# One-hot construction in the edge-placement loop, with an index operand kept in PSUM

A Trainium2 kernel in raw Bass, reviewed for correctness before it was run.

## The reference

~~~python
import numpy as np
import jax
import jax.numpy as jnp
def _softmax(x, axis=-1):
    return jax.nn.softmax(x, axis=axis)
def _gelu(x):
    return jax.nn.gelu(x, approximate=True)
def _silu(x):
    return jax.nn.silu(x)
def _sigmoid(x):
    return jax.nn.sigmoid(x)
def _layernorm(x, axis=-1, eps=1e-05):
    m = jnp.mean(x, axis=axis, keepdims=True)
    v = jnp.var(x, axis=axis, keepdims=True)
    return (x - m) / jnp.sqrt(v + eps)
def _scatter_add(tgt, idx, src, axis=0):
    return tgt.at[idx].add(src)
def _segment_sum(src, seg, n):
    return jax.ops.segment_sum(src, seg, n)
kernel_name = 'mk_gps_d1_gnn_r8_4f2f99'
def setup_inputs(seed: int=0):
    np.random.seed(seed)
    _w = jnp.asarray
    def _rec_inputs():
        import jax
        import jax.numpy as jnp
        _gk = jax.random.key(seed)
        x = -0.0002117 + 1 * jax.random.normal(jax.random.fold_in(_gk, 1), (12500, 256), jnp.float32)
        src = jax.random.randint(jax.random.fold_in(_gk, 2), (200000,), 0, 12500, jnp.int32)
        dst = jax.random.randint(jax.random.fold_in(_gk, 3), (200000,), 0, 12500, jnp.int32)
        _o = jnp.argsort(dst, stable=True)
        src = src[_o]
        dst = dst[_o]
        edge_weight = jax.random.uniform(jax.random.fold_in(_gk, 12), (200000,), jnp.float32, 0.0, 1)
        return (x, src, dst, edge_weight)
    x, src, dst, edge_weight = _rec_inputs()
    def _L0_gnn_setup():
        import jax, jax.numpy as jnp
        import numpy as np
        N_NODES = 12500
        N_EDGES = 400000
        IN_F = 256
        OUT_F = 256
        key = jax.random.key(seed)
        k1, k2, k3, k4, k5, k6 = jax.random.split(key, 6)
        H = jax.random.normal(k1, (N_NODES, IN_F), dtype=jnp.float32)
        row = jax.random.randint(k2, (N_EDGES,), 0, N_NODES)
        col = jax.random.randint(k3, (N_EDGES,), 0, N_NODES)
        edge_index = jnp.stack([row, col], axis=0)
        edge_vals = jax.random.uniform(k4, (N_EDGES,), dtype=jnp.float32)
        stdv = 1.0 / np.sqrt(OUT_F)
        W = jax.random.uniform(k5, (IN_F, OUT_F), dtype=jnp.float32, minval=-stdv, maxval=stdv)
        b = jax.random.uniform(k6, (OUT_F,), dtype=jnp.float32, minval=-stdv, maxval=stdv)
        return {'H': H, 'edge_index': edge_index, 'edge_vals': edge_vals, 'W': W, 'b': b}
    _L0_gnn_all = _L0_gnn_setup()
    _L0_gnn_in = {k: v for k, v in _L0_gnn_all.items() if k in ('W', 'b')}
    del _L0_gnn_all
    def _L0_mix_setup():
        import jax, jax.numpy as jnp
        import numpy as np
        NUM_HEADS = 8
        key = jax.random.key(seed)
        ks = jax.random.split(key, 5)
        B, N, C = (8, 2048, 256)
        x = jax.random.normal(ks[0], (B, N, C), dtype=jnp.float32)
        Wq = jax.random.normal(ks[1], (C, C), dtype=jnp.float32) * 0.02
        Wkv = jax.random.normal(ks[2], (2 * C, C), dtype=jnp.float32) * 0.02
        Wproj = jax.random.normal(ks[3], (C, C), dtype=jnp.float32) * 0.02
        bproj = jnp.zeros((C,), dtype=jnp.float32)
        return {'x': x, 'Wq': Wq, 'Wkv': Wkv, 'Wproj': Wproj, 'bproj': bproj}
    _L0_mix_all = _L0_mix_setup()
    _L0_mix_in = {k: v for k, v in _L0_mix_all.items() if k in ('Wq', 'Wkv', 'Wproj', 'bproj')}
    del _L0_mix_all
    def _L0_ffn_setup():
        import jax, jax.numpy as jnp
        import numpy as np
        D_MODEL = 256
        EXPERT_DIM = 512
        NUM_EXPERTS = 8
        TOP_K = 2
        SEQ_LEN = 256
        BATCH = 2
        key = jax.random.key(seed)
        ks = jax.random.split(key, 8)
        s = 0.02
        x = jax.random.normal(ks[0], (SEQ_LEN, BATCH, D_MODEL), dtype=jnp.float32)
        Wg = jax.random.normal(ks[1], (D_MODEL, NUM_EXPERTS), dtype=jnp.float32) * s
        bg = jax.random.normal(ks[2], (NUM_EXPERTS,), dtype=jnp.float32) * s
        bias = jnp.zeros((NUM_EXPERTS,), dtype=jnp.float32)
        W1 = jax.random.normal(ks[3], (NUM_EXPERTS, D_MODEL, EXPERT_DIM), dtype=jnp.float32) * s
        b1 = jax.random.normal(ks[4], (NUM_EXPERTS, EXPERT_DIM), dtype=jnp.float32) * s
        W2 = jax.random.normal(ks[5], (NUM_EXPERTS, EXPERT_DIM, D_MODEL), dtype=jnp.float32) * s
        b2 = jax.random.normal(ks[6], (NUM_EXPERTS, D_MODEL), dtype=jnp.float32) * s
        return {'x': x, 'Wg': Wg, 'bg': bg, 'bias': bias, 'W1': W1, 'b1': b1, 'W2': W2, 'b2': b2}
    _L0_ffn_all = _L0_ffn_setup()
    _L0_ffn_in = {k: v for k, v in _L0_ffn_all.items() if k in ('Wg', 'bg', 'bias', 'W1', 'b1', 'W2', 'b2')}
    del _L0_ffn_all
    return {'x': x, 'src': src, 'dst': dst, 'edge_weight': edge_weight, 'L0_gnn_W': _L0_gnn_in['W'], 'L0_gnn_b': _L0_gnn_in['b'], 'L0_mix_Wq': _L0_mix_in['Wq'], 'L0_mix_Wkv': _L0_mix_in['Wkv'], 'L0_mix_Wproj': _L0_mix_in['Wproj'], 'L0_mix_bproj': _L0_mix_in['bproj'], 'L0_ffn_Wg': _L0_ffn_in['Wg'], 'L0_ffn_bg': _L0_ffn_in['bg'], 'L0_ffn_bias': _L0_ffn_in['bias'], 'L0_ffn_W1': _L0_ffn_in['W1'], 'L0_ffn_b1': _L0_ffn_in['b1'], 'L0_ffn_W2': _L0_ffn_in['W2'], 'L0_ffn_b2': _L0_ffn_in['b2']}
def reference(x, src, dst, edge_weight, L0_gnn_W, L0_gnn_b, L0_mix_Wq, L0_mix_Wkv, L0_mix_Wproj, L0_mix_bproj, L0_ffn_Wg, L0_ffn_bg, L0_ffn_bias, L0_ffn_W1, L0_ffn_b1, L0_ffn_W2, L0_ffn_b2):
    import jax
    import jax.numpy as jnp
    def _L0_gnn_ref(H, edge_index, edge_vals, W, b):
        import jax, jax.numpy as jnp
        import numpy as np
        N_NODES = 12500
        N_EDGES = 400000
        IN_F = 256
        OUT_F = 256
        HW = H @ W
        row, col = (edge_index[0], edge_index[1])
        msgs = edge_vals[:, None] * HW[col]
        AHW = jax.ops.segment_sum(msgs, row, num_segments=N_NODES)
        return AHW + b
    def _L0_mix_ref(x, Wq, Wkv, Wproj, bproj):
        import jax, jax.numpy as jnp
        import numpy as np
        NUM_HEADS = 8
        B, N, C = x.shape
        h = NUM_HEADS
        d = C // h
        q = jnp.einsum('bnc,oc->bno', x, Wq).reshape(B, N, h, d).transpose(0, 2, 1, 3)
        kv = jnp.einsum('bnc,oc->bno', x, Wkv).reshape(B, N, 2, h, d)
        k = kv[:, :, 0].transpose(0, 2, 1, 3)
        v = kv[:, :, 1].transpose(0, 2, 1, 3)
        q = jax.nn.elu(q) + 1.0
        k = jax.nn.elu(k) + 1.0
        k_sum = k.sum(axis=2)
        D_inv = 1.0 / jnp.maximum(jnp.einsum('bhnd,bhd->bhn', q, k_sum), 1e-06)
        context = jnp.einsum('bhnd,bhne->bhde', k, v)
        attn = jnp.einsum('bhnd,bhde->bhne', q, context) * D_inv[..., None]
        out = attn.transpose(0, 2, 1, 3).reshape(B, N, C)
        out = jnp.einsum('bnc,oc->bno', out, Wproj) + bproj
        return out
    def _L0_ffn_ref(x, Wg, bg, bias, W1, b1, W2, b2):
        import jax, jax.numpy as jnp
        import numpy as np
        D_MODEL = 256
        EXPERT_DIM = 512
        NUM_EXPERTS = 8
        TOP_K = 2
        SEQ_LEN = 256
        BATCH = 2
        x_flat = x.reshape(-1, D_MODEL)
        gate_logits = x_flat @ Wg + bg + bias
        topk_vals, topk_idx = jax.lax.top_k(gate_logits, TOP_K)
        topk_w = jax.nn.softmax(topk_vals, axis=-1)
        combine = (jax.nn.one_hot(topk_idx, NUM_EXPERTS, dtype=x.dtype) * topk_w[..., None]).sum(axis=1)
        h = jax.nn.relu(jnp.einsum('td,edh->teh', x_flat, W1) + b1)
        y = jnp.einsum('teh,ehd->ted', h, W2) + b2
        out = jnp.einsum('ted,te->td', y, combine)
        return out.reshape(x.shape)
    edge_index = jnp.stack([src, dst])
    xn = _layernorm(x, axis=-1)
    x = x + _L0_gnn_ref(xn, edge_index, edge_weight, L0_gnn_W, L0_gnn_b) + _L0_mix_ref(xn[None], L0_mix_Wq, L0_mix_Wkv, L0_mix_Wproj, L0_mix_bproj)[0]
    x = x + _L0_ffn_ref(_layernorm(x, axis=-1)[None], L0_ffn_Wg, L0_ffn_bg, L0_ffn_bias, L0_ffn_W1, L0_ffn_b1, L0_ffn_W2, L0_ffn_b2)[0]
    return x
_drawn_inputs = setup_inputs
def setup_inputs(seed=0):
    import zlib
    import numpy as np
    out = dict(_drawn_inputs(seed))
    spreads = {'L0_mix_bproj': (0.0, 0.1), 'L0_ffn_bias': (0.0, 0.288)}
    factors = {'L0_mix_Wq': 8.0,
     'L0_mix_Wkv': 8.0,
     'L0_mix_Wproj': 8.0,
     'L0_ffn_bg': 7.191,
     'L0_ffn_b1': 22.746,
     'L0_ffn_b2': 6.529}
    for name, (base, spread) in spreads.items():
        noise = np.random.default_rng([zlib.crc32(name.encode()), seed]).standard_normal(out[name].shape)
        drawn = base * np.exp(spread * noise) if base else spread * noise
        out[name] = jnp.asarray(drawn.astype(out[name].dtype))
    for name, factor in factors.items():
        out[name] = (out[name] * factor).astype(out[name].dtype)
    return out
~~~

## The kernel before

This version passed the check below.

Parts that the change does not touch are left out, as marked.

~~~python
from contextlib import ExitStack
from concourse.bass import DynSlice
class Steps:
    def __init__(self, eng, sem):
        self.eng, self.sem, self.base, self.count = eng, sem, 0, 0
    def done(self, instruction):
        instruction.then_inc(self.sem, 1)
        self.count += 1
    def settle(self):
        self.eng.wait_ge(self.sem, self.base + self.count)
    def mark(self):
        return self.base + self.count
    def reach(self, mark):
        self.eng.wait_ge(self.sem, mark)
def load_offsets(eng, name, row, first, count, top):
    registers = name if isinstance(name, list) else [eng.alloc_register(f"{name}{i}") for i in range(count)]
    eng.load(registers, row[0:1, first:first + count] if isinstance(first, int) else row[0:1, DynSlice(first, count)])
    return [eng.snap(r, min_val=0, max_val=top) for r in registers]
def gps_layer(nc, x, src, dst, edge_weight, gnn_W, gnn_b, mix_Wq, mix_Wkv, mix_Wproj, mix_bproj,
              ffn_Wg, ffn_bg, ffn_bias, ffn_W1, ffn_b1, ffn_W2, ffn_b2, out):
    import concourse.bass as bass
    from concourse import mybir
    F32, BF16, I32 = mybir.dt.float32, mybir.dt.bfloat16, mybir.dt.int32
    ALU, ACT, AX = mybir.AluOpType, mybir.ActivationFunctionType, mybir.AxisListType.X
    ds = bass.ds
    Offset = bass.IndirectOffsetOnAxis
    P = 128
    N, C = x.shape
    E = src.shape[0]
    KC = C // P
    NB = -(-N // P)
    LAST = N - (NB - 1) * P
    PAIRS = NB // 2
    HEADS, HD = 8, 32
    EXPERTS, _, HID = ffn_W1.shape
    KH = HID // P
    EPS = 1e-5
    NG = -(-E // P)
    GC = 21
    K = -(-NG // GC)
    NGP = K * GC
    SEG = -(-NG // P)
    NCOL = SEG * P
    FULL_SEG = NG // P
    TAIL = NG - FULL_SEG * P
    TAIL_FULL = (E - FULL_SEG * P * P) // P
    TAIL_REST = E - FULL_SEG * P * P - TAIL_FULL * P
    STEP = 3
    M = K // STEP
    GS = STEP * GC
    CG = GC * P
    R = 32
    G8 = 8
    PER = R // G8
    SLOTS = P * R
    PIECES = 4
    PAD = 1 << 14
    assert NB * 2 * (G8 - 1) + CG <= SLOTS and K % STEP == 0 and NCOL >= NGP and M % 5 == 0 and TAIL_REST
    SET, SETS, RING = 4, 4, 8
    TT = -(-((NG * P + NB * (P - 1)) // P) // SET) * SET
    RSEG = -(-TT // P)
    TC = RSEG * P
    LIST = 1 << (TC * P // G8 + SLOTS // G8 - 1).bit_length()
    PART_MAX = 4
    TSETS = TT // SET
    assert (TSETS // SETS + 1) * SETS * SET <= TC and TSETS % SETS
    TURNS_G = TSETS // SETS
    MIX_TURN = PAIRS + 2
    AHEAD_SETS = 5
    MIX_LAST = (MIX_TURN + PAIRS) // 2
    XG = 8
    XGROUPS = -(-NB // XG)
    assert MIX_TURN + 1 + PAIRS < TURNS_G and 2 * PAIRS == NB and MIX_TURN % 2 and RING == 2 * SETS
    TURN = 7
    TB = 2 * TURN
    TURNS = PAIRS // TURN
    TURNS_1 = TURNS * 3 // 7
    HALF_PAIRS = [TURNS_1 * TURN, (TURNS - TURNS_1) * TURN]
    HALF_BEGIN = [0, HALF_PAIRS[0]]
    NBX = 2 * max(HALF_PAIRS)
    CR = C + 4
    BT = C + KH + 4
    UX = [(4 * n * P + EXPERTS * (2 * P - 1)) // (2 * P) for n in HALF_PAIRS]
    UXS = sum(UX)
    GROUPS = UXS // 4
    UNIT_RING = 4
    ROUTED, AHEAD, SPREAD = 9, 6, 44
    BESIDE = 3
# ... lines 89 to 91 left out
    h_table = nc.dram_tensor("h_table", (NB * P, C), F32, kind="Internal").ap()
    xt_dram = nc.dram_tensor("xt_dram", (PAIRS, P, KC * 2 * P), F32, kind="Internal").ap()
    lists = nc.dram_tensor("lists", (G8 * LIST, G8 * PIECES), BF16, kind="Internal").ap()
    block_dram = nc.dram_tensor("block_dram", (NCOL * P,), BF16, kind="Internal").ap()
    xtile_dram = nc.dram_tensor("xtile_dram", (2, 2, P), I32, kind="Internal").ap()
    x_sorted = [nc.dram_tensor(f"x_sorted{i}", (UX[i] * 2 * P, CR), F32, kind="Internal").ap() for i in range(2)]
    with ExitStack() as whole:
        def sem(name):
            return whole.enter_context(nc.semaphore(name))
        def sb(name, shape, dtype, scope=whole):
            return scope.enter_context(nc.sbuf_tensor(name, shape, dtype))
# ... lines 103 to 115 left out
        block_g = sb("block_g", [P, NCOL, 2], BF16, sorting)
        counts = sb("counts", [P, K, GC, 2], F32, sorting)
        place_f = sb("place_f", [P, K, GC, 2], F32, sorting)
        place_i = sb("place_i", [P, K, GC, 2], I32, sorting)
        place_bf = sb("place_bf", [P, K, GC, 2, 2], BF16, sorting)
        run_n = sb("run_n", [P, 3, K], F32, sorting)
        run_i = sb("run_i", [P, 4, K], I32, sorting)
# ... lines 123 to 138 left out
        iota_b = sb("iota_b", [P, NB], BF16, sorting)
        iota_q = sb("iota_q", [P, P], BF16, sorting)
        row_no = sb("row_no", [P, 1], F32, sorting)
        pos_i = sb("pos_i", [P, 3, GS], I32, sorting)
# ... lines 143 to 165 left out
        hot_t = sb("hot_t", [P, STEP, CG], BF16, sorting)
        hot_q = sb("hot_q", [P, STEP, GC, P], BF16, sorting)
        hot_r = sb("hot_r", [P, GS, R], BF16, sorting)
        hot_w = sb("hot_w", [P, STEP, GC, R, 2], F32, sorting)
        from_q = sb("from_q", [P, STEP * PER, P + 2], BF16, sorting)
        sorting.close()
        acc = sb("acc", [P, NB, CR], F32)
        acc_flat = acc[:, :, :].rearrange("p b c -> p (b c)")
        LENT = NB // 7 - 3
# ... lines 175 to 245 left out
        bank = [whole.enter_context(nc.psum_tensor(f"bank{i}", [P, 512], F32)) for i in range(8)]
# ... lines 247 to 364 left out
        LISTED = [64 * len(range(i, K, 4)) for i in range(4)]
        PARTS = [(0, 1), (1, 5), (5, 9), (9, RSEG)]
# ... lines 367 to 376 left out
        BLANK = -(-UX[1] // M)
        N_BLANKS = 2 + 2 * -(-UX[1] // BLANK)
        def blank_units(eng, half, first, end):
            to = x_sorted[half].rearrange("(t j p) c -> j p t c", j=2, p=P)
            for j in range(2):
                eng.dma_start(to[j][:, first:end, :],
                              blank_rows[:, half, j, :].unsqueeze(1).to_broadcast([P, end - first, CR])).then_inc(s_blank, 16)
        STORED = [16 * len(range(i, PAIRS, 4)) for i in range(4)]
        N_SOURCE_LOADS, N_EDGE_LOADS = 3, 6
        TURNED = SEG + -(-SEG // 4)
        BANK_BATCHES = 512 // (2 * GS)
        @block.sync
        def _(sp):
# ... lines 390 to 399 left out
            def load_group(j):
                to = x_buf[:, j % 3 * 4:j % 3 * 4 + 4, :]
                if j < XGROUPS - 1:
                    sp.dma_start(to.rearrange("p g (u c) -> p (g u) c", u=2),
                                 x_full[:, XG * j:XG * (j + 1), :]).then_inc(s_x_group[j % 3], 16)
                else:
                    load_last_pair(sp, to[:, 0, :].rearrange("p (u c) -> p u c", u=2), s_x_group[j % 3])
            for j in range(3):
# ... lines 408 to 416 left out
            for h in range(G8):
                wide = lists[h * LIST:h * LIST + TC * P // G8, :].rearrange("(p t) c -> p (t c)", p=P)
                sp.dma_start(wide.rearrange("p (n c) -> p n c", c=2 * C),
                             zeros_list[:, 0:C].bitcast(BF16).unsqueeze(1).to_broadcast([P, TC * PIECES // (2 * C), 2 * C])).then_inc(s_zeroed, 16)
            blank_units(sp, 0, 0, UX[0])
            def bring_rows(c):
# ... lines 423 to 458 left out
            def bring_x(i, half):
                pair = i * 2 + (half - MIX_TURN - 1)
                if isinstance(pair, int) and pair == PAIRS - 1:
                    sp.wait_ge(s_mix, pair - 1)
                    load_last_pair(sp, x_in[:, half, :, :], s_x_in[half])
                else:
                    if pair >= 2:
                        sp.wait_ge(s_mix, pair - 1)
# ... lines 467 to 488 left out
            def keep(turn):
                first, end = turn * TB, turn * TB + TB
                if turn < TURNS - 1:
                    sp.dma_start(out[first * P:end * P, :].rearrange("(b p) c -> p b c", p=P),
                                 acc[:, first:end, 0:C]).then_inc(s_kept[turn], 16)
                else:
                    sp.dma_start(out[first * P:(NB - 1) * P, :].rearrange("(b p) c -> p b c", p=P),
                                 acc[:, first:NB - 1, 0:C]).then_inc(s_kept[turn], 16)
# ... lines 497 to 513 left out
            def load_experts(half):
                sp.dma_start(xtile_row[:, :, half * UX[0]:half * UX[0] + UX[half]],
                             xtile_dram[half, :, 0:UX[half]].unsqueeze(0)).then_inc(s_xtile_row[half], 16)
            sp.wait_ge(s_route_done, 1)
            store_experts(0)
# ... lines 519 to 544 left out
        def _(pool):
# ... lines 546 to 555 left out
            pool.iota(iota_b[:, :], [[1, NB]], base=0, channel_multiplier=0, allow_small_or_imprecise_dtypes=True)
            pool.iota(iota_q[:, :], [[1, P]], base=0, channel_multiplier=0, allow_small_or_imprecise_dtypes=True)
            pool.iota(row_no[:, :], [[1, 1]], base=0, channel_multiplier=1, allow_small_or_imprecise_dtypes=True)
            pool.iota(slot_group[:, :, :], [[0, STEP], [1, PER]], base=0, channel_multiplier=PER,
# ... lines 560 to 678 left out
            for turn in range(TURNS):
                pool.wait_ge(s_kept[turn], 32 if turn == TURNS - 1 else 16)
            sends, sent = 4 * HALF_PAIRS[1], 0
            for u in range(UX[0]):
# ... lines 683 to 698 left out
        def _(act):
            steps = Steps(act, s_act)
            for r in range(-(-SEG // 4)):
                n = min(4, SEG - 4 * r) * P
                act.wait_ge(s_block_psum, r + 1)
                act.activation(block_g[:, 4 * P * r:4 * P * r + n, :],
                               bank[7 - r % 2][:, 0:n].unsqueeze(2).to_broadcast([P, n, 2]), ACT.Copy).then_inc(s_block_g, 1)
            act.wait_ge(s_const, 3)
            def row_stats(j):
                first, n = XG * j, min(XG, NB - XG * j)
                act.wait_ge(s_x_group[j % 3], 16 * (j // 3 + 1) if j < XGROUPS - 1 else 16 * (j // 3 + 3))
                rows_of = x_buf[:, j % 3 * 4:j % 3 * 4 + 4, :].rearrange("p g (u c) -> p (g u) c", u=2)
                for i in range(n):
# ... lines 712 to 726 left out
            def load_pair(g):
# ... lines 728 to 731 left out
                if g < PAIRS - 1:
                    act.dma_start(pair_of(g % 4), x_pairs[g]).then_inc(s_x_pair[g % 4], 16)
                else:
                    load_last_pair(act, pair_of(g % 4), s_x_pair[g % 4])
            def store_xt(g):
# ... lines 737 to 750 left out
            for i in range(TURNED):
                act.wait_ge(s_turned, i + 1)
                ps = bank[7 - 2 * (i % 2)]
                if i < SEG:
                    act.activation(words_bf[:, i * P:(i + 1) * P, :], ps[:, :].rearrange("p (c t) -> p t c", c=PIECES),
                                   ACT.Copy).then_inc(s_turned_out, 1)
                else:
                    a = (i - SEG) * 4 * P
                    n = min(4 * P, NCOL - a)
                    act.activation(rank_g[:, a:a + n], ps[:, 0:n], ACT.Copy, scale=0.5).then_inc(s_turned_out, 1)
            act.wait_ge(s_row_scale, 1)
            def normalise(g):
                act.wait_ge(s_x_pair[g % 4], 16 * (g // 4 + 1) if g < PAIRS - 1 else 16 * (g // 4 + 3))
                if g >= 2:
                    act.wait_ge(s_xt_psum, g - 1)
# ... lines 766 to 822 left out
            def fill_acc(piece):
                act.activation(acc[:, 7 * piece:7 * piece + 7, 0:C], bias_row[:, :].unsqueeze(1).to_broadcast([P, 7, C]),
                               ACT.Copy).then_inc(s_acc_made, 1)
            join(0)
# ... lines 827 to 839 left out
            def split_k(unit, first=False):
# ... lines 841 to 849 left out
                if first:
                    act.activation(v_sb[:, 0, :, 0:P], made[:, 0, :, :], ACT.Copy)
                    act.activation(v_sb[:, 1, :, 0:P], made[:, 1, :, :], ACT.Identity, scale=row_ok[:, 1, 0:1]).then_inc(s_v, 1)
                else:
                    act.activation(v_sb[:, :, :, 0:P], made, ACT.Copy).then_inc(s_v, 1)
            act.wait_ge(s_late, 2)
# ... lines 856 to 858 left out
            def split_q(g, first=False):
                act.wait_ge(s_q_psum, g + 1)
                if first:
                    act.wait_ge(s_k, PAIRS)
                else:
                    act.wait_ge(s_qn, g)
                act.activation(exp_kq[:, :], bank[4][:, :], ACT.Exp)
# ... lines 866 to 928 left out
        def _(pe):
# ... lines 930 to 951 left out
            for i in range(TURNED):
# ... lines 953 to 957 left out
                if i < SEG:
                    for c in range(PIECES):
                        piece = word[:, c // 2, i, :].bitcast(BF16).rearrange("p (j c) -> p j c", c=2)[:, :, c % 2]
                        last = nc.tensor.matmul(ps[:, c * P:(c + 1) * P], piece, ident_s[:, :], start=True, stop=True)
                else:
                    if i == SEG:
                        pe.wait_ge(s_rank, 1)
# ... lines 965 to 977 left out
            def look(m):
                if m:
                    pe.wait_ge(s_found, m)
                nc.tensor.matmul(bank[4][:, 0:4 * GS].rearrange("p (g c) -> p g c", c=4), ident_s[:, :],
                                 rank_g[:, m * GS:(m + 1) * GS].unsqueeze(2).to_broadcast([P, GS, 4]),
                                 start=True, stop=True, skip_group_check=True)
                for c in range(STEP):
                    pe.wait_ge(s_hot_t, m * STEP + c + 1)
                    for g in range(GC):
                        at = 4 * (c * GC + g)
                        nc.tensor.matmul(bank[4][:, at:at + 4], hot_t[0:NB, c, g * P:(g + 1) * P],
                                         place_bf[0:NB, m * STEP + c, g, :, :].rearrange("p h c -> p (h c)"),
                                         start=False, stop=True, skip_group_check=True)
                pe.wait_ge(s_from_q, m + 1)
                for i in range(STEP * PER):
                    c, u = i // PER, i % PER
                    at = C + 3 * i
                    nc.tensor.matmul(bank[4][:, at:at + 3], from_q[:, i, 2:P + 2], jump_bf[:, m * STEP + c, 0:3],
                                     start=True, stop=False, skip_group_check=True)
                    next_run = from_q[:, i - 1, 2:P + 2] if u else from_q[:, i + PER - 1, 1:P + 1]
                    last = nc.tensor.matmul(bank[4][:, at + 2:at + 3], next_run, jump_bf[:, m * STEP + c, 3:4],
                                            start=False, stop=True, skip_group_check=True)
                last.then_inc(s_looked, 1)
            def place(c):
                pe.wait_ge(s_hot_w, c + 1)
                if c >= 2:
                    pe.wait_ge(s_placed_out, c - 1)
                for g in range(GC):
                    last = nc.tensor.matmul(bank[2 + c % 2][:, 0:P], hot_q[:, c % STEP, g, :],
                                            hot_w[:, c % STEP, g, :, :].rearrange("p r w -> p (r w)").bitcast(BF16),
                                            start=(g == 0), stop=(g == GC - 1))
                last.then_inc(s_placed, 1)
            def transpose_rows(g):
# ... lines 1011 to 1062 left out
            def aggregate(k, slot, first=False):
                pe.wait_ge(s_select, k + 1)
                if first:
                    pe.wait_ge(s_message[slot % SETS], slot // SETS * 64 + 64)
                else:
                    pe.wait_ge(s_message[slot % SETS], (k - slot % SETS) * 16 + 64)
                if not (first and slot < 2):
# ... lines 1070 to 1110 left out
            def context(first=False):
                for u in range(2):
                    for h in range(KC):
                        at, k_cols = h * (P + 1), act_kq[:, u * C + h * P:u * C + (h + 1) * P]
                        if first and u == 1:
                            nc.tensor.matmul(bank[7][:, at:at + P], k_cols, v_sb[:, u, h, 0:P],
                                             start=False, stop=True, skip_group_check=True)
                            last = nc.tensor.matmul(bank[7][:, at + P:at + P + 1], k_cols, row_ok[:, 1, 0:1],
                                                    start=False, stop=True, skip_group_check=True)
                        else:
                            last = nc.tensor.matmul(bank[7][:, at:at + P + 1], k_cols, v_sb[:, u, h, 0:P + 1],
                                                    start=(first and u == 0 and h == 0), stop=True, skip_group_check=True)
# ... lines 1123 to 1162 left out
            def mix_turn(i, half, first=False):
                g = i * 2 + (half - MIX_TURN - 1)
                for slot in aggregate_turn(i, half):
                    if slot == 0:
                        pe.wait_ge(s_xt_in[half], i * 16 - 16 * half)
                        if first:
                            pe.wait_ge(s_mixw, 2)
                        else:
                            pe.wait_ge(s_q_split, g)
                        for o in range(KC):
# ... lines 1173 to 1177 left out
                    elif slot == 2:
                        pe.wait_ge(s_q, g + 1)
                        if first:
                            pe.wait_ge(s_mixw, 3)
                        else:
                            pe.wait_ge(s_qn, g)
                        for h in range(KC):
# ... lines 1185 to 1187 left out
                    elif slot == 3:
                        pe.wait_ge(s_qn, g + 1)
                        if not first:
                            pe.wait_ge(s_mix_added, g)
                        pe.wait_ge(s_x_in[half], i * 16 + (16 - 16 * (MIX_TURN // 2 + 1)) + (32 if isinstance(g, int) and g == PAIRS - 1 else 0))
                        for u in range(2):
                            nc.tensor.matmul(bank[6][:, u * C:(u + 1) * C], ident[:, :], x_in[:, half, u, :], start=True, stop=False)
# ... lines 1195 to 1325 left out
        def _(dve):
            steps = Steps(dve, s_dve)
            V = nc.vector
# ... lines 1329 to 1340 left out
            def ranks_and_words():
                H = P // 2
# ... lines 1343 to 1351 left out
                def add(d):
                    steps.reach(added[d - 1] if d > 1 else made[d])
                    steps.done(V.tensor_tensor(rank_a[:, :, d:H], rank_a[:, :, d:H], same[:, d % 3, :, 0:H - d], ALU.add))
                    added[d] = steps.mark()
# ... lines 1356 to 1380 left out
            for b in range(M):
# ... lines 1382 to 1384 left out
                V.tensor_tensor(onehot[:, b % 2, :, :].rearrange("p g (n u) -> p g n u", u=2),
                                block_g[:, b * GS:(b + 1) * GS, :].unsqueeze(2).to_broadcast([P, GS, NB // 2, 2]),
                                iota_b[:, :].rearrange("p (n u) -> p n u", u=2).unsqueeze(1).to_broadcast([P, GS, NB // 2, 2]),
                                ALU.is_equal).then_inc(s_hots, 1)
                for _ in range(2):
# ... lines 1390 to 1407 left out
            steps.settle()
            for g in range(1, GC):
                steps.done(V.tensor_tensor(place_f[:, :, g, 0], place_f[:, :, g - 1, 0], counts[:, :, g - 1, 1], ALU.add))
                steps.settle()
            run = run_n[:, 0, :]
            steps.done(V.tensor_tensor(run, place_f[:, :, GC - 1, 0], counts[:, :, GC - 1, 1], ALU.add))
            steps.settle()
            here, step, turn = run, 1, 0
# ... lines 1416 to 1425 left out
            steps.done(V.tensor_copy(run_i[:, 0, :], run_f[:, 0, :]))
            steps.settle()
            V.tensor_copy(tiles_f[:, 0:1], tiles_i[:, :]).then_inc(s_tables, 1)
            steps.done(V.tensor_single_scalar(run_i[:, 1, :], run_i[:, 0, :], G8 - 1, ALU.bitwise_and))
            steps.done(V.tensor_single_scalar(run_i[:, 2, :], run_i[:, 0, :], 3, ALU.logical_shift_right))
            steps.settle()
            steps.done(V.tensor_copy(run_f[:, 1, :], run_i[:, 1, :]))
            steps.done(V.tensor_copy(run_f[:, 2, :], run_i[:, 2, :]))
            steps.settle()
            steps.done(V.tensor_tensor(run_f[:, 3, :], run_f[:, 1, :], run, ALU.add))
            steps.done(V.tensor_scalar(run_f[:, 8, :], run, 1.0, float(LIST), ALU.min, ALU.mult))
            steps.settle()
            steps.done(V.tensor_scalar(run_i[:, 3, :], run_f[:, 3, :], float(G8 - 1), None, ALU.add))
            steps.settle()
            steps.done(V.tensor_single_scalar(run_i[:, 3, :], run_i[:, 3, :], 3, ALU.logical_shift_right))
            steps.settle()
            steps.done(V.tensor_tensor(jump_bf[:, :, 2], run_f[:, 8, :], run_f[:, 1, :], ALU.mult))
            V.scalar_tensor_tensor(run_f[:, 4, :], run_f[:, 8, :], 1.0 / LIST, run_i[:, 3, :], ALU.mult, ALU.mult).then_inc(s_tables, 1)
            steps.settle()
            steps.done(V.tensor_scalar(jump_bf[:, :, 3], jump_bf[:, :, 2], -1.0, None, ALU.mult))
            dve.wait_ge(s_table_psum, 1)
            steps.done(V.tensor_scalar(tiles_f[:, 1:2], bank[0][:, 0:1], float(P // G8), None, ALU.mult))
            steps.done(V.tensor_tensor(tiles_f[:, 2:3], bank[0][:, 0:1], tiles_f[:, 0:1], ALU.add))
            dve.wait_ge(s_table_psum, 2)
            steps.done(V.tensor_copy(run_f[:, 5, :], bank[1][:, 0:K]))
            steps.settle()
            steps.done(V.scalar_tensor_tensor(run_f[:, 7, :], run_f[:, 2, :], tiles_f[:, 1:2], run_f[:, 5, :],
                                              ALU.add, ALU.subtract))
            steps.settle()
            V.scalar_tensor_tensor(run_f[:, 7, :], run_f[:, 7, :], is_block[:, :], spill_at[:, :, :].rearrange("p a b -> p (a b)")[:, 0:K],
                                   ALU.mult, ALU.add).then_inc(s_tables, 1)
            steps.done(V.scalar_tensor_tensor(run_f[:, 6, :], run_f[:, 5, :], float(G8), run_f[:, 1, :], ALU.mult, ALU.add))
            for i in range(PER):
                steps.done(V.tensor_scalar(dest_i[:, :, i], run_f[:, 5, :], float(PER - 1 - i), None, ALU.add))
            steps.settle()
            steps.done(V.tensor_tensor(place_f[:, :, :, 0], place_f[:, :, :, 0],
                                       run_f[:, 6, :].unsqueeze(2).to_broadcast([P, K, GC]), ALU.add))
            steps.done(V.tensor_single_scalar(dest_i[:, :, :], dest_i[:, :, :], 2, ALU.logical_shift_right))
            steps.settle()
            steps.done(V.tensor_tensor(place_f[:, :, :, 1], place_f[:, :, :, 0], counts[:, :, :, 0], ALU.add))
            steps.done(V.tensor_copy(first_q[:, :, :, :].rearrange("p k i u -> p (k i) u"),
                                     dest_i[:, :, :].rearrange("p k i -> p (k i)").unsqueeze(2).to_broadcast([P, K * PER, 2])))
            dve.wait_ge(s_table_psum, 3)
            steps.done(V.tensor_copy(run_i[:, 1, :], bank[2][:, 0:K]))
            steps.settle()
            steps.done(V.tensor_single_scalar(run_i[:, 2, :], run_i[:, 1, :], 255, ALU.bitwise_and))
            def flat_4(t):
                return t[:, :, :, :].rearrange("p k g h -> p (k g h)")
            steps.done(V.tensor_copy(flat_4(place_i), flat_4(place_f)))
            steps.settle()
            steps.done(V.tensor_copy(jump_bf[:, :, 1], run_i[:, 2, :]))
            steps.done(V.tensor_tensor(jump_bf[:, :, 0], bank[2][:, 0:K], run_i[:, 2, :], ALU.subtract))
            steps.done(V.tensor_single_scalar(flat_4(place_i), flat_4(place_i), R - 1, ALU.bitwise_and))
            steps.settle()
            low = place_bf[:, :, :, :, :].rearrange("p k g h c -> p (k g h) c")
            steps.done(V.tensor_copy(low[:, :, 1], flat_4(place_i)))
            steps.done(V.tensor_tensor(low[:, :, 0], flat_4(place_f), flat_4(place_i), ALU.subtract))
            steps.settle()
            V.engine_nop().then_inc(s_tables, 1)
            pairs_q = iota_q[:, :].rearrange("p (n u) -> p n u", u=2).unsqueeze(1)
            def find_rows(c):
                dve.wait_ge(s_rows[c % STEP], 16 * (c // STEP + 1))
                V.tensor_scalar(hot_t[0:NB, c % STEP, :].rearrange("p (n j) -> p n j", n=3), rows[0:NB, c % STEP, :, 0:CG // 3], row_no[0:NB, :], None,
                                ALU.is_equal).then_inc(s_hot_t, 1)
            def find_third(c, n):
                if n == 0:
                    dve.wait_ge(s_rows[c % STEP], 16 * (c // STEP + 1))
                made = V.tensor_scalar(hot_t[0:NB, c % STEP, n * CG // 3:(n + 1) * CG // 3], rows[0:NB, c % STEP, n, 0:CG // 3], row_no[0:NB, :], None,
                                       ALU.is_equal)
                if n == 2:
                    made.then_inc(s_hot_t, 1)
            def find_runs(m):
                n = STEP * PER
                first = first_q[:, m * STEP:(m + 1) * STEP, :, :].rearrange("p k i u -> p (k i) u")
                V.tensor_tensor(from_q[:, :, 2:P + 2].rearrange("p i (n u) -> p i n u", u=2), pairs_q.to_broadcast([P, n, P // 2, 2]),
                                first.unsqueeze(2).to_broadcast([P, n, P // 2, 2]), ALU.is_ge).then_inc(s_from_q, 1)
            def found_step(m, ahead):
                dve.wait_ge(s_looked, m + 1)
                look = bank[4][:, 0:4 * GS].rearrange("p (g h c) -> p g h c", h=2, c=2)
                jump = bank[4][:, C:C + 3 * STEP * PER].rearrange("p (k i c) -> p k i c", k=STEP, c=3)
                for h in range(2):
                    half = slice(h * P // 2, (h + 1) * P // 2)
                    steps.done(V.tensor_reduce(pos_f[half, :], look[half, :, h, :], AX, ALU.add))
                steps.done(V.tensor_reduce(dest_f[:, :, :], jump, AX, ALU.add))
                at = steps.mark()
                if ahead:
                    find_runs(m + 1)
                steps.reach(at)
                steps.done(V.tensor_copy(pos_i[:, 0, :], pos_f[:, :]))
                V.tensor_tensor(dest_i[:, m * STEP:(m + 1) * STEP, :], dest_f[:, :, :], slot_group[:, :, :], ALU.add).then_inc(s_dest, 1)
                steps.settle()
                steps.done(V.tensor_single_scalar(pos_i[:, 1, :], pos_i[:, 0, :], 5, ALU.logical_shift_right))
                steps.done(V.tensor_single_scalar(pos_i[:, 2, :], pos_i[:, 0, :], R - 1, ALU.bitwise_and))
                at = steps.mark()
                if ahead:
                    find_rows(m * STEP + STEP)
                steps.reach(at)
                V.engine_nop().then_inc(s_found, 1)
                if m:
                    dve.wait_ge(s_hot_w, m * STEP)
                for i, pair in ((1, q_pair), (2, r_pair)):
                    steps.done(V.tensor_copy(pair[:, :, :], pos_i[:, i, :].unsqueeze(2).to_broadcast([P, GS, 2])))
                steps.settle()
            WORD_STEPS = 512 // (2 * GS)
            def bring_words(m):
                if m:
                    dve.wait_ge(s_hot_w, m * STEP)
                n = min(WORD_STEPS, M - m) * GS
                steps.done(V.tensor_copy(bank[7][:, 0:2 * n], record_0[:, m * GS:m * GS + n, :].rearrange("p g w -> p (g w)").bitcast(F32)))
            def hot_words(c, hot_r_made, between):
                i = c % STEP
                if c >= STEP:
                    dve.wait_ge(s_placed, c - STEP + 1)
                mine = slice(i * GC, (i + 1) * GC)
                steps.done(V.tensor_tensor(hot_q[:, i, :, :].rearrange("p g (n u) -> p g n u", u=2),
                                           pairs_q.to_broadcast([P, GC, P // 2, 2]),
                                           q_pair[:, mine, :].unsqueeze(2).to_broadcast([P, GC, P // 2, 2]), ALU.is_equal))
                between(2 * i + 1)
                if i == 0:
                    steps.reach(hot_r_made)
                at = c // STEP % WORD_STEPS * GS + i * GC
                words = bank[7][:, 2 * at:2 * (at + GC)].rearrange("p (g w) -> p g w", w=2)
                V.tensor_tensor(hot_w[:, i, :, :, :], hot_r[:, mine, :].unsqueeze(3).to_broadcast([P, GC, R, 2]),
                                words.unsqueeze(2).to_broadcast([P, GC, R, 2]), ALU.mult).then_inc(s_hot_w, 1)
            dve.wait_ge(s_turned_out, TURNED)
            steps.done(V.memset(from_q[:, :, 0:2], 0.0))
            for c in range(STEP):
                find_rows(c)
            steps.settle()
            find_runs(0)
            for m in range(M):
                found_step(m, m + 1 < M)
                steps.done(V.tensor_tensor(hot_r[:, :, :].rearrange("p g (n u) -> p g n u", u=2),
                                           pairs_q[:, :, 0:R // 2, :].to_broadcast([P, GS, R // 2, 2]),
                                           r_pair[:, :, :].unsqueeze(2).to_broadcast([P, GS, R // 2, 2]), ALU.is_equal))
                if m % WORD_STEPS == 0:
                    bring_words(m)
                made = steps.mark()
                def between(i):
                    if m + 1 < M:
                        find_third(m * STEP + STEP + 1 + i // 3, i % 3)
                for c in range(STEP):
                    between(2 * c)
                    hot_words(m * STEP + c, made, between)
            dve.wait_ge(s_late, 2)
            V.tensor_scalar(past_tile[:, :], iota_tile[:, :], tiles_f[:, 2:3], None, ALU.is_ge).then_inc(s_past, 1)
            def select_tile(k, j):
                return V.tensor_scalar(select[:, k % 2, j, :], iota_n[:, :], records[:, k * SET + j, 1:2].bitcast(F32),
                                       records[:, k * SET + j, 2:3].bitcast(F32), ALU.is_equal, ALU.mult)
            def add_set(slot, blocks):
                for j in range(SET):
                    to = acc_flat[:, ds(blocks[j], C)]
                    ps = bank[(slot % 2) * 2 + j // 2][:, (j % 2) * C:(j % 2 + 1) * C]
                    added = V.tensor_tensor(to, to, ps, ALU.add)
                    if j < SET - 1:
                        steps.done(added)
                        steps.settle()
                added.then_inc(s_added, 1)
            block_registers = [dve.alloc_register(f"block{j}") for j in range(SET)]
            def set_turn(k, slot, i, first=False):
                dve.wait_ge(s_records, part_of(k))
                for j in range(SET):
                    made = select_tile(k, j)
                made.then_inc(s_select, 1)
                if not first:
                    blocks = load_offsets(dve, block_registers, tile_row, k * SET - SET, SET, (NB - 1) * CR)
                    if not (isinstance(k, int) and k == 1):
                        dve.wait_ge(s_added, k - 1)
                    dve.wait_ge(s_agg, k)
                    add_set((slot - 1) % RING, blocks)
            for nth, (a, b) in enumerate(PARTS):
                dve.wait_ge(s_back_out, b)
                if nth:
                    dve.wait_ge(s_records, nth)
                part = slice(a * P, b * P)
                w1_i, w2_i, fa, fb = found[:, part, 0], found[:, part, 1], found_a[:, 0:(b - a) * P], found_b[:, 0:(b - a) * P]
                steps.done(V.tensor_single_scalar(records[:, part, 0], w1_i, (1 << 14) - 1, ALU.bitwise_and))
                steps.done(V.tensor_scalar(fa, w1_i, 19, P - 1, ALU.logical_shift_right, ALU.bitwise_and))
                steps.done(V.tensor_scalar(fb, w1_i, 16, 7, ALU.logical_shift_right, ALU.bitwise_and))
                steps.settle()
                steps.done(V.tensor_copy(records[:, part, 1].bitcast(F32), fa))
                steps.settle()
                steps.done(V.tensor_scalar(fa, w2_i, (1 << 13) - 1, 3, ALU.bitwise_and, ALU.logical_shift_left))
                steps.settle()
                steps.done(V.tensor_tensor(fb, fb, fa, ALU.bitwise_or))
                steps.settle()
                steps.done(V.tensor_scalar(fa, w2_i, 16, 16, ALU.logical_shift_right, ALU.logical_shift_left))
# ... lines 1613 to 1749 left out
            def gate_turn(turn, half, read=True):
                dve.wait_ge(s_kept[turn], 32 if turn == TURNS - 1 else 16)
                for j in range(TURN):
                    normalise(turn * TURN + j)
# ... lines 1754 to 1771 left out
            def route_half(half):
# ... lines 1773 to 1776 left out
                for i in range(2):
                    steps.done(V.tensor_tensor(lg, lg, gate_b[:, i, :].unsqueeze(1).to_broadcast([P, nb, EXPERTS]), ALU.add))
                    steps.settle()
                    yield
                def over_experts(col):
                    return small[:, col, 0:nb].unsqueeze(2).to_broadcast([P, nb, EXPERTS])
                def over_blocks(row):
                    return row.unsqueeze(1).to_broadcast([P, nb, EXPERTS])
                def best(i):
                    steps.done(V.tensor_reduce(small[:, i, 0:nb], lg, AX, ALU.max))
# ... lines 1787 to 1824 left out
                steps.done(V.tensor_tensor(top_w[:, 1, mine], top_w[:, 1, mine], top_w[:, 0, mine], ALU.mult))
                steps.done(V.tensor_copy(acc[:, mine, C + 1:C + 2], top_w[:, 0, mine].unsqueeze(2)))
                steps.settle()
                yield
                steps.done(V.tensor_copy(acc[:, mine, C + 2:C + 3], top_w[:, 1, mine].unsqueeze(2)))
                steps.done(V.tensor_copy(acc[:, mine, C + 3:C + 4], small[:, 2, 0:nb].unsqueeze(2)))
                if half:
                    steps.settle()
# ... lines 1833 to 1854 left out
                for e in range(1, EXPERTS):
                    steps.done(V.tensor_tensor(ends[:, 0, e:e + 1], ends[:, 0, e:e + 1], ends[:, 0, e - 1:e], ALU.add))
                    steps.settle()
                    yield
                steps.done(V.tensor_tensor(xcmp[:, :], iota_x[:, 0:1].to_broadcast([P, EXPERTS]), ends[:, 0, :], ALU.is_ge))
                steps.done(V.memset(ends[:, 1, 0:1], 0.0))
                steps.done(V.tensor_scalar(ends[:, 1, 1:EXPERTS], ends[:, 0, 0:EXPERTS - 1], float(2 * P), None, ALU.mult))
# ... lines 1862 to 1870 left out
                if half:
                    dve.wait_ge(s_rank_out, 1)
                else:
                    steps.done(V.tensor_copy(rk.rearrange("p b e -> p (b e)"), bank[4][:, 0:nb * EXPERTS]))
                steps.settle()
# ... lines 1876 to 1970 left out
_INS = ["x", "src", "dst", "edge_weight", "L0_gnn_W", "L0_gnn_b", "L0_mix_Wq", "L0_mix_Wkv", "L0_mix_Wproj",
        "L0_mix_bproj", "L0_ffn_Wg", "L0_ffn_bg", "L0_ffn_bias", "L0_ffn_W1", "L0_ffn_b1", "L0_ffn_W2", "L0_ffn_b2"]
def kernel(**inputs):
# ... lines 1974 to 1979 left out
    for name in _INS:
        a = np.ascontiguousarray(inputs[name])
        arrays[f"in_{name}"] = a
        args.append(nc.dram_tensor(f"in_{name}", a.shape, mybir.dt.from_np(a.dtype), kind="ExternalInput").ap())
    out = nc.dram_tensor("out", inputs["x"].shape, mybir.dt.float32, kind="ExternalOutput").ap()
# ... lines 1985 to 1987 left out
~~~

## The change

The placement loop builds `hot_q` on VectorE by comparing an index row with `q_pair`, both read from SBUF. Two SBUF inputs also take the read interface that VectorE shares with GpSimd. The change copies `iota_q` once into columns 384 to 511 of `bank[4]`, which `look` does not write. One of every three `hot_q` comparisons then reads the index row from PSUM, which frees the shared interface for GpSimd during that instruction.

~~~diff
--- before.py
+++ after.py
@@ -1482,8 +1482,10 @@
             steps.done(V.tensor_tensor(low[:, :, 0], flat_4(place_f), flat_4(place_i), ALU.subtract))
             steps.settle()
             V.engine_nop().then_inc(s_tables, 1)
             pairs_q = iota_q[:, :].rearrange("p (n u) -> p n u", u=2).unsqueeze(1)
+            iota_psum = bank[4][:, 384:384 + P]
+            pairs_psum = iota_psum.rearrange("p (n u) -> p n u", u=2).unsqueeze(1)
             def find_rows(c):
                 dve.wait_ge(s_rows[c % STEP], 16 * (c // STEP + 1))
                 V.tensor_scalar(hot_t[0:NB, c % STEP, :].rearrange("p (n j) -> p n j", n=3), rows[0:NB, c % STEP, :, 0:CG // 3], row_no[0:NB, :], None,
                                 ALU.is_equal).then_inc(s_hot_t, 1)
@@ -1537,9 +1539,9 @@
                 if c >= STEP:
                     dve.wait_ge(s_placed, c - STEP + 1)
                 mine = slice(i * GC, (i + 1) * GC)
                 steps.done(V.tensor_tensor(hot_q[:, i, :, :].rearrange("p g (n u) -> p g n u", u=2),
-                                           pairs_q.to_broadcast([P, GC, P // 2, 2]),
+                                           (pairs_psum if i == 1 else pairs_q).to_broadcast([P, GC, P // 2, 2]),
                                            q_pair[:, mine, :].unsqueeze(2).to_broadcast([P, GC, P // 2, 2]), ALU.is_equal))
                 between(2 * i + 1)
                 if i == 0:
                     steps.reach(hot_r_made)
@@ -1548,8 +1550,9 @@
                 V.tensor_tensor(hot_w[:, i, :, :, :], hot_r[:, mine, :].unsqueeze(3).to_broadcast([P, GC, R, 2]),
                                 words.unsqueeze(2).to_broadcast([P, GC, R, 2]), ALU.mult).then_inc(s_hot_w, 1)
             dve.wait_ge(s_turned_out, TURNED)
             steps.done(V.memset(from_q[:, :, 0:2], 0.0))
+            steps.done(V.tensor_copy(iota_psum, iota_q[:, :]))
             for c in range(STEP):
                 find_rows(c)
             steps.settle()
             find_runs(0)
~~~

## The check

The check is the build for the chip, then a run in the instruction-level simulator with its race detector on. The run must end, and the outputs must be finite and agree with the reference within bounds. The ways it can end:

A. it passes
B. a data race: two accesses to the same memory (SBUF, PSUM or DRAM) that nothing orders, a PSUM bank conflict among them
C. a semaphore race: a wait that different increments can meet, or an increment or clear that is not ordered with a wait and can change what the wait sees
D. deadlock or hang: instructions wait on each other for ever, whether the build finds the cycle, the simulator stops, or the run times out
E. NaN or inf turns up in an output or on the way
F. wrong values: finite, but they differ from the reference by more than the check allows
G. a read of memory that was never written or still holds another tile's data, or an access out of bounds
H. the build refuses the kernel: no space, an operand or instruction that the hardware rules do not allow, or a check of the builder such as low-precision accumulation
I. the chip stops the program with an error

## The review, before the run

**Sizes.** N = 12500 gives NB = 98. E = 200000 gives NG = 1563, K = 75, M = 25, STEP = 3 and GS = 63. `look` writes `bank[4]` columns 0 to 251 (`4 * GS` = 252) and 256 to 291 (`C + 3 * i`, 12 slots). The new `iota_psum` takes columns 384 to 511. No bytes are shared and the slice ends inside the bank.

**Values and written-bits (safe).** The matmuls in `look` with `start=True` clear the bank's bits but not its data, as the Trainium skill's "PSUM — Partial Sum Buffer" says. The copied row therefore survives all 25 calls. VectorE only reads it back, so the bits do not matter to it. The values 0 to 127 are exact in fp32 and bf16, so `is_equal` gives the same result.

**Operand rules (safe).** The copy writes 4-byte elements to PSUM. `hot_q` has one PSUM input and one SBUF input, and the broadcast shape `[P, GC, 64, 2]` is unchanged.

**Same-engine order (safe).** The copy is counted by `steps.done`. The `steps.settle()` after the three `find_rows` calls covers it before any `hot_words`. The extra increment goes through `Steps.count`, so later marks shift with it.

**Other semaphores (safe).** `s_hot_t`, `s_hot_w`, `s_found`, `s_looked` and `s_placed` keep their counts and order. No new cross-engine wait exists, so no new cycle can form.

**Bank 4 between TensorE and VectorE (least trusted).** Before the change, the two engines took strict turns on this bank. VectorE read it in `found_step(m)` after `dve.wait_ge(s_looked, m + 1)`. TensorE wrote it again in `look(m + 1)` only after `pe.wait_ge(s_found, m)`, called with m + 1. The final `V.engine_nop().then_inc(s_found, 1)` in `found_step` marked the end of VectorE's use.

The new read comes after that release. Trip m runs as follows:
- `found_step(m)` issues `find_runs(m + 1)` and `find_rows(3m + 3)`, then raises `s_found` to m + 1. TensorE may now start `look(m + 1)`: the identity matmul into columns 0 to 251, then the 21 matmuls of c = 0.
- `between(0)`, `between(1)` and `between(2)` finish the thirds of `hot_t` row 3m + 4. `between(2)` raises `s_hot_t` to 3m + 5, which is what `pe.wait_ge(s_hot_t, m * STEP + c + 1)` needs for c = 1 of `look(m + 1)`.
- VectorE's next step is `hot_words(3m + 1)` with i = 1. It reads `pairs_psum` from `bank[4]` over 21 * 128 = 2688 elements. With a PSUM fp32 operand at one element per cycle, that is about 2.8 µs.
- In that window TensorE may issue 21 matmuls into columns 84 to 167 of the same bank.

Nothing makes these matmuls of `look(m + 1)` wait for this read. The columns differ, but both engines use partitions 0 to 127 of one bank. The same PSUM page gives the conflict unit as bank by 32-partition quadrant, disjoint columns included.

The initial copy has the same exposure. `V.tensor_copy(iota_psum, iota_q[:, :])` follows the wait on `s_turned_out`. In `look(0)` the identity matmul precedes the first `s_hot_t` wait, and `if m:` skips `s_found`. No visible wait orders that matmul against the copy.

**What could close it.** The TensorE driver loop is left out of the listing. If it ran `place(3m)` to `place(3m + 2)` before `look(m + 1)`, the `s_hot_w` waits would order the later reads. A separate `s_found`, raised before any `hot_w`, would then be redundant. It and the early `hot_t` thirds suggest `look(m + 1)` overlaps the hot words of trip m. The visible code keeps other banks exclusive: `place` alternates banks 2 and 3 behind `s_placed_out`, and the edge words sit alone in bank 7.

**Later use of bank 4.** The `split_q` phase reads all 512 columns as new matmul output. `place(74)` waits for `s_hot_w` 75, so the index row is no longer needed by then.

Chances: A 14%, B 77%, C 1%, D 1%, E 1%, F 2%, G 2%, H 1%, I 1%.

Forecast: B

## The result

The version failed with a data race.

~~~text
PsumBankConflict: PSUM bank conflict (core 0): PE WRITE(bank4) and the earlier DVE WRITE(bank4) both use PSUM bank 4, partitions 0-31, and nothing orders them: the earlier instruction is DVE instruction #248 and engine PE is only synchronized with DVE instructions through #246. Two engines may not access one 2048-byte PSUM bank within the same 32-partition quadrant at the same time, reads included and whether or not their bytes overlap (here partitions 0-127 on DVE and 0-127 on PE): the bank is one single-ported RAM per partition and the hardware does not arbitrate. On trn2 the NEFF runs to completion and NRT reports TRAINIUM_NC_ERROR_TYPE_PSUM_COLLISION (NRT_EXEC_COMPLETED_WITH_ERR, code 1004), a colliding read can return corrupted data and a colliding Activation or DVE write is mostly dropped; measured for every pairing of a PE write, an Activation read or write and a DVE read or write in one block, clean across quadrants and across banks. Order the two with a semaphore wait, or put them on different banks. (neuron-cc's scheduler fences such pairs, in a pass concourse does not run; Tile serializes the accesses to each PSUM bank.)
Prior Instruction I-25274 : DVE TensorCopy out=[dt.float32@bank4_set+384:[[512, 128], [1, 128]]] in=[dt.bfloat16@iota_q_set:[[128, 128], [1, 128]]]  update:S[s_dve]++1
Current Instruction I-13628 :  PE Matmult wait:S[s_first_w]>=16 out=[dt.float32@bank4_set:[[512, 128], [1, 252]]] in=[dt.bfloat16@rank_g_set:[[1664, 128], [1, 63], [0, 4]], dt.bfloat16@ident_s_set:[[128, 128], [1, 128]]] start_tensor_calc=True stop_tensor_calc=True tile_size=(128, 128) tile_position=(0, 0) 
~~~

## The repair

A later version passed the same check. Against the failing version:

~~~diff
--- before.py
+++ after.py
@@ -1477,19 +1477,19 @@
             steps.done(V.tensor_tensor(jump_bf[:, :, 0], bank[2][:, 0:K], run_i[:, 2, :], ALU.subtract))
             steps.done(V.tensor_single_scalar(flat_4(place_i), flat_4(place_i), R - 1, ALU.bitwise_and))
             steps.settle()
             low = place_bf[:, :, :, :, :].rearrange("p k g h c -> p (k g h) c")
             steps.done(V.tensor_copy(low[:, :, 1], flat_4(place_i)))
             steps.done(V.tensor_tensor(low[:, :, 0], flat_4(place_f), flat_4(place_i), ALU.subtract))
             steps.settle()
             V.engine_nop().then_inc(s_tables, 1)
             pairs_q = iota_q[:, :].rearrange("p (n u) -> p n u", u=2).unsqueeze(1)
-            iota_psum = bank[4][:, 384:384 + P]
+            iota_psum = bank[7][:, 512 - P:512]
             pairs_psum = iota_psum.rearrange("p (n u) -> p n u", u=2).unsqueeze(1)
             def find_rows(c):
                 dve.wait_ge(s_rows[c % STEP], 16 * (c // STEP + 1))
                 V.tensor_scalar(hot_t[0:NB, c % STEP, :].rearrange("p (n j) -> p n j", n=3), rows[0:NB, c % STEP, :, 0:CG // 3], row_no[0:NB, :], None,
                                 ALU.is_equal).then_inc(s_hot_t, 1)
             def find_third(c, n):
                 if n == 0:
                     dve.wait_ge(s_rows[c % STEP], 16 * (c // STEP + 1))
                 made = V.tensor_scalar(hot_t[0:NB, c % STEP, n * CG // 3:(n + 1) * CG // 3], rows[0:NB, c % STEP, n, 0:CG // 3], row_no[0:NB, :], None,
@@ -1522,19 +1522,19 @@
                 if ahead:
                     find_rows(m * STEP + STEP)
                 steps.reach(at)
                 V.engine_nop().then_inc(s_found, 1)
                 if m:
                     dve.wait_ge(s_hot_w, m * STEP)
                 for i, pair in ((1, q_pair), (2, r_pair)):
                     steps.done(V.tensor_copy(pair[:, :, :], pos_i[:, i, :].unsqueeze(2).to_broadcast([P, GS, 2])))
                 steps.settle()
-            WORD_STEPS = 512 // (2 * GS)
+            WORD_STEPS = (512 - P) // (2 * GS)
             def bring_words(m):
                 if m:
                     dve.wait_ge(s_hot_w, m * STEP)
                 n = min(WORD_STEPS, M - m) * GS
                 steps.done(V.tensor_copy(bank[7][:, 0:2 * n], record_0[:, m * GS:m * GS + n, :].rearrange("p g w -> p (g w)").bitcast(F32)))
             def hot_words(c, hot_r_made, between):
                 i = c % STEP
                 if c >= STEP:
                     dve.wait_ge(s_placed, c - STEP + 1)
~~~

## Which parts matter

Each of these was run through the same check:

- only the part of the repair at lines 1486 to 1486 (from `iota_psum = bank[4][:, 384:384 + P]`) of the failing version: gave wrong values ("output 0 (12500, 256): relative error 4.641e-01 (under 2e-2 is asked for); farthest at (12270, 44): -1.8570464849472046 for -7.9985032081604")
- only the part of the repair at lines 1531 to 1531 (from `WORD_STEPS = 512 // (2 * GS)`) of the failing version: failed with a data race, as before

## Why

**The fault.** The change put the index row into `bank[4][:, 384:384 + P]`. TensorE already uses that bank in `look`. The columns are disjoint: `look` writes 0 to 251 and 256 to 291, the row sits in 384 to 511. The check judges by bank and 32-partition quadrant, not by bytes. Both engines cover partitions 0 to 127 of one bank, so they need an order.

The prior instruction in the message is the VectorE `TensorCopy` from `iota_q` to `bank4_set+384`. That is `steps.done(V.tensor_copy(iota_psum, iota_q[:, :]))`. The current instruction is the matmul of `rank_g` against `ident_s` into 252 columns of `bank4_set`, the first matmul of `look`. Its `rank_g_set` operand prints no offset, so `m * GS` is 0 and the call is `look(0)`.

In `look(0)`, `if m:` skips `pe.wait_ge(s_found, m)`. The first `s_hot_t` wait comes only after the identity matmul. The copy raises only `s_dve`, through `Steps`. VectorE's later `steps.settle()` waits for the copy on VectorE's own side and tells TensorE nothing.

The message says TensorE knows VectorE only through #246, while the copy is #248. That count fits the `engine_nop` raising `s_tables` as #246 and the `from_q` memset as #247. The numbering itself is not shown line by line.

**The repair.** Two lines change, and both are needed.

- `iota_psum = bank[7][:, 512 - P:512]` removes the race. With this line alone the check reached the output comparison and reported no race. In the visible placement code, `look` writes bank 4 and `place` writes banks 2 and 3. Bank 7 holds the words that VectorE itself writes and reads. Its earlier users in the visible code, the turning matmuls and ScalarE's evacuations, are finished when `dve.wait_ge(s_turned_out, TURNED)` passes, just before the copy.
- `WORD_STEPS = (512 - P) // (2 * GS)` makes room. The old value is 512 // 126 = 4, so `bring_words(0)` fills 4 * 126 = 504 columns. It runs after the one-time copy and overwrites columns 384 to 503, which are index entries 0 to 119. Nothing copies the row again, so the `i == 1` comparisons read record words. This is the run with relative error 4.641e-01. The new value is 384 // 126 = 3, which fills 378 columns and stops short of 384.

The second line alone left the race as before, because the row was still in bank 4. It has nothing to do with the race. It pays for the space that the first line takes.

This is a cure and does not merely silence the check: in the visible placement code the row now lies in a bank that only VectorE touches, and the repaired version passed.

**Not settled.** The check stopped at the first conflict. The reads of `pairs_psum` in `hot_words` come after `found_step` has raised `s_found`, so in the visible code `look(m + 1)` can run beside them. The TensorE driver loop is left out, so whether they would have conflicted too is not shown. Ordering only the initial copy before `look(0)` was not run. No run shows whether the PSUM operand makes the loop faster.

## On a chip

Yes, whenever the two accesses overlap in time: the Trainium skill's page "PSUM — Partial Sum Buffer" says that the hardware does not arbitrate such a pair, that the run ends with status 1004, and that a colliding VectorE write is mostly dropped. A lost copy would leave data other than the index values in the row, which every `i == 1` comparison then reads. How often the copy and the matmul would really overlap on a chip is not shown.

## The review in hindsight

The review was right, in both the letter and the cause. The step that decided it was to judge bank 4 by bank and quadrant after showing the columns disjoint, and then to look for a wait in `look(0)`: "the identity matmul precedes the first `s_hot_t` wait, and `if m:` skips `s_found`". That is exactly the pair in the message.

The one real flaw is the ranking. The review put the `hot_words` reads first and treated the copy as a second case with "the same exposure". The reads depend on the TensorE driver loop, which is left out. The copy does not depend on it in the same way: `place(0)` waits for `s_hot_w`, which VectorE raises only after `found_step(0)` has waited for `s_looked`, so `look(0)` has to come before any `place`. The ordering offered under "What could close it" therefore could not have covered the copy. Seeing that would have made it the leading case, with a wait in the left-out code before `look(0)` as the remaining doubt.

## What to carry to other kernels

When data is parked in free columns of a PSUM bank, check every engine that touches that bank in the same quadrants, not just whether the columns are disjoint. Look at the first trip separately, because a guard such as `if m:` drops a wait that later trips have, and an increment on an engine's own bookkeeping semaphore does not order another engine that does not wait on it. When the data moves to a bank that one engine owns, recount that bank's other contents: here the move alone traded the race for wrong values until the batch size shrank.
